# A change to a kernel

A Trainium2 kernel in raw Bass. Each change is traced through the code before it is run; then its result is given, and at the end why.

## The inputs

From the reference program:

~~~python
kernel_name = 'mk_audio_tower_d2_tok_audfeat512_r4_db443b'
~~~

The reference program's inputs, by name, type and shape:

~~~text
x: float32 [8, 4096, 128]
L0_tok_W: float32 [1, 128]
L0_tok_b: float32 [1]
L0_attn_ln_w: float32 [128]
L0_attn_Wc: float32 [128, 64]
L0_attn_Wqkv: float32 [64, 384]
L0_attn_Wreso: float32 [64, 16]
L0_attn_qn_w: float32 [32]
L0_attn_kn_w: float32 [32]
L0_attn_Wg: float32 [64, 128]
L0_attn_head_decay: float32 [4]
L0_attn_temperature: float32 [1]
L0_attn_Wp: float32 [128, 128]
L0_attn_mem_w: float32 [128]
L0_ffn_Wr: float32 [128, 8]
L0_ffn_br: float32 [8]
L0_ffn_W1: float32 [8, 128, 512]
L0_ffn_b1: float32 [8, 512]
L0_ffn_W2: float32 [8, 512, 128]
L0_ffn_b2: float32 [8, 128]
L1_attn_video_embeds: float32 [128, 64, 128]
L1_attn_Wq: float32 [128, 128]
L1_attn_bq: float32 [128]
L1_attn_Wk: float32 [128, 128]
L1_attn_bk: float32 [128]
L1_attn_Wv: float32 [128, 128]
L1_attn_bv: float32 [128]
L1_attn_Wo: float32 [128, 128]
L1_attn_bo: float32 [128]
L1_ffn_router_w: float32 [128, 8]
L1_ffn_w1: float32 [8, 128, 512]
L1_ffn_b1: float32 [8, 512]
L1_ffn_w2: float32 [8, 512, 128]
L1_ffn_b2: float32 [8, 128]
L1_ffn_gamma: float32 [8, 128]
L1_ffn_beta: float32 [8, 128]
~~~

## The kernel

This version passes the check below. Parts that the changes do not touch are left out, as marked.

~~~python
from contextlib import ExitStack
import numpy as np
import concourse.bass as bass
from concourse import mybir
F32 = mybir.dt.float32
F32R = mybir.dt.float32r
BF16 = mybir.dt.bfloat16
I32 = mybir.dt.int32
U32 = mybir.dt.uint32
ALU = mybir.AluOpType
ACT = mybir.ActivationFunctionType
X = mybir.AxisListType.X
ds = bass.ds
P = 128
B, S, D = 8, 4096, 128
BLOCK, TOP = 128, 16
L = S // BLOCK * TOP
N = B * L
G = N // P
# ... lines 20 to 23 left out
E, F = 8, 512
FC = F // P
VID, FR, H1, DH1 = 128, 64, 2, 64
KEYS = VID * FR
KC = 512
VC = KC // FR
NKC = KEYS // KC
# ... lines 31 to 37 stand in the diff
def shape_constants():
    p = np.arange(P)
    block = np.zeros((P, H0, V1))
    for h in range(H0):
        block[h * DH0:(h + 1) * DH0, h] = 1.0
    pos = np.arange(TB)[None, :] * P + p[:, None]
    inv = (1.0 / np.float32(10000.0) ** (np.arange(0, DH0, 2, dtype=np.float32) / DH0)).astype(np.float32)
    ang = pos[..., None].astype(np.float32) * inv
    e = np.arange(E)
    def row(v):
        return np.broadcast_to(np.asarray(v, np.float64).reshape(1, -1), (P, np.size(v)))
    cols = {
        "ident": np.eye(P),
        "causal": (p[None, :] >= p[:, None]) * 1.0,
        "before": (p[:, None] < p[None, :]) * 1.0,
        "headblock": block.reshape(P, -1),
        "cos": np.concatenate([np.cos(ang), np.cos(ang)], -1).reshape(P, -1),
        "sin": np.concatenate([-np.sin(ang), np.sin(ang)], -1).reshape(P, -1),
# ... lines 56 to 62 stand in the diff
        "lane": row(np.arange(P)),
        "token1": np.arange(G)[None, :] * P + p[:, None] + 1.0,
        "spare": (np.arange(SLOT_TILES[2])[None, :] % E) * P + p[:, None],
    }
    at, off = {}, 0
    for k, v in cols.items():
        at[k] = slice(off, off + v.shape[1])
# ... lines 70 to 72 left out
class Steps:
    def __init__(self, engine, semaphore):
        self.engine, self.semaphore, self.base, self.k = engine, semaphore, 0, 0
    def mark(self, instruction):
        instruction.then_inc(self.semaphore, 1)
        self.k += 1
    def wait(self):
        self.engine.wait_ge(self.semaphore, self.base + self.k)
    def wait_apart(self, mark):
        self.wait()
        self.engine.memset(mark, 0.0)
    def then(self, instruction):
        self.mark(instruction)
        self.wait()
    def turn(self, i, per):
        self.outer, self.per = self.base + self.k, per
        self.base, self.k = self.outer + i * per, 0
    def end(self, turns):
        assert self.k == self.per, (self.k, self.per)
        self.base, self.k = self.outer + turns * self.per, 0
class Kept:
    def __init__(self, nc, ctx, has):
        def sb(n, s, d=F32):
            return ctx.enter_context(nc.sbuf_tensor(n, s, d))
# ... lines 97 to 100 left out
        self.values = sb("values", [P, H1, KEYS // P, DH1])
# ... lines 102 to 108 left out
        self.result_dram = {k: nc.dram_tensor(f"result{k}", [SPARE + k * N, D], F32).ap() for k in SLOT_TILES}
    def const(self, name):
        return self.consts[:, AT[name]]
# ... lines 112 to 121 left out
def clear_semaphores(nc, first, last):
    with nc.Block() as block:
        @block.gpsimd
        def _(pool):
            pool.sem_clear(range(first.num, last.num + 1))
class LayerNorm:
    def __init__(self, nc, ctx, phase, scale=1.0, eps=LN_EPS):
        sb, _, sem = allocators(nc, ctx, phase)
        self.scale, self.eps = scale, eps
        self.stats, self.mv = sb("stats", [P, G, 6]), sb("mv", [P, G, 2])
        self.square, self.root = sb("square", [P, G]), sb("root", [P, G])
        self.steps, self.square_ready, self.root_ready = sem("norm_steps"), sem("square_ready"), sem("root_ready")
    def roots(self, pool, K):
        for b in range(B):
            part = slice(b * TB, (b + 1) * TB)
            pool.wait_ge(self.square_ready, b + 1)
            inverse_root(pool, K, self.root[:, part], self.square[:, part]).then_inc(self.root_ready, 1)
    def batches(self, dve, hidden, rows, ready, ring=B, used=None, after=None):
        for b in range(B + 1):
            if b < B:
                for g in range(b * TB, (b + 1) * TB):
                    dve.bn_stats(self.stats[:, g, :], hidden[:, g, :]).then_inc(self.steps, 1)
            if b > 0:
                dve.wait_ge(self.root_ready, b)
                if used and b > ring:
                    dve.wait_ge(used, b - ring)
                for g in range((b - 1) * TB, b * TB):
                    ins = dve.tensor_scalar(rows[:, g % (ring * TB), 0:D], hidden[:, g, :], self.mv[:, g, 0:1], self.root[:, g:g + 1],
                                            ALU.subtract, ALU.mult)
                ins.then_inc(ready, 1)
            if b < B:
                dve.wait_ge(self.steps, b * 2 * TB + TB)
                for g in range(b * TB, (b + 1) * TB):
                    dve.bn_aggr(self.mv[:, g, :], self.stats[:, g, :]).then_inc(self.steps, 1)
                dve.wait_ge(self.steps, (b + 1) * 2 * TB)
                part = slice(b * TB, (b + 1) * TB)
                dve.tensor_scalar(self.square[:, part], self.mv[:, part, 1], self.scale, self.eps, ALU.mult, ALU.add).then_inc(self.square_ready, 1)
            if after:
                after(b)
def select_and_project(nc, a, K):
    with ExitStack() as ctx:
        sb, ps, sem = allocators(nc, ctx, "select")
# ... lines 164 to 173 left out
        rows = sb("rows", [P, 2, TOP], U32)
# ... lines 175 to 197 left out
        ident = K.const("ident")
        per_token = [P, 2 * CT, D]
        with nc.Block() as block:
# ... lines 201 to 280 left out
            def _(act):
# ... lines 282 to 307 left out
                def chunk(c, s, ahead):
# ... lines 309 to 312 left out
                    for h in range(H1):
                        act.wait_ge(keys_ready, c * H1 + h + 1)
                        act.activation(K.keys[:, ds(c * KC + h * KEYS, KC)], psK[:, h, :], ACT.Identity,
                                       bias=bk2[:, h:h + 1]).then_inc(key_highs, 1)
# ... lines 317 to 346 left out
def retention(nc, a, K):
    with ExitStack() as ctx:
        sb, _, sem = allocators(nc, ctx, "retention")
        qk = sb("qk", [P, G, 2 * D])
        params = sb("params", [P, G, H0, 4])
        square = sb("square", [P, B * TB * 2 * H0])
# ... lines 353 to 366 left out
        rows_in = [sem(f"values_gates_in{i}") for i in range(2)]
# ... lines 368 to 375 left out
        ident = K.const("ident")
# ... lines 377 to 443 left out
                        steps.then(dve.tensor_tensor(cld[:, 0].rearrange("p (i h) -> p i h", i=TB), K.const("steps")[:, :, None].to_broadcast([P, TB, H0]),
                                                     rate[:, 0:1, :].to_broadcast([P, TB, H0]), ALU.mult))
# ... lines 446 to 511 left out
                    def turn_rows(b):
                        pe.wait_ge(xn_ready, b + 1)
                        if b > 1:
                            pe.wait_ge(xnT_copied, b - 1)
                        for i in range(TB):
                            mm = pe.transpose(psT[:, b % 2, i * P:(i + 1) * P], rows[:, (b % RING) * TB + i, :], ident)
                        mm.then_inc(xnT_ready, 1)
# ... lines 519 to 546 left out
        with ExitStack() as inner:
# ... lines 548 to 550 left out
            values = sb2("values", [P, 2, TB, H0, V1])
            swap = sb2("swap", [P, TB * 2 * D])
            turn = sb2("turn", [P, TB * 2 * D])
# ... lines 554 to 560 left out
            ms, root = sb2("ms", [P, 2, 2]), sb2("root", [P, 2, 2])
# ... lines 562 to 571 left out
            with nc.Block() as block:
# ... lines 573 to 580 left out
                def _(pool):
# ... lines 582 to 601 left out
                    def add_rows(p):
                        pool.wait_ge(y_read, p + 1)
                        rows = K.hidden[:, tile_of(p, 0):tile_of(p, 2), :]
# ... lines 605 to 647 left out
                def _(dve):
# ... lines 649 to 685 left out
                    def divide(p):
# ... lines 687 to 694 left out
                        dve.tensor_tensor(o[:].rearrange("p t (h d) -> p t h d", h=H0), acc[:, :, :, 0:DH0],
                                          den[:, 1, :, :, None].to_broadcast([P, 2, H0, DH0]), ALU.mult).then_inc(o_done, 1)
# ... lines 697 to 702 left out
                    def mask(p):
# ... lines 704 to 706 left out
                        dve.tensor_tensor(probs[:, p % 2], psS[:, :, 0:2 * P].rearrange("p h (t l) -> p h t l", t=2),
                                          K.const("causal")[:, None, None, :].to_broadcast([P, H0, 2, P]), ALU.mult).then_inc(probs_ready, 1)
                    def keep_states(b):
# ... lines 710 to 712 left out
                        dve.tensor_tensor(states[:], psW[:, 0:(TB - 1) * H0 * V1].rearrange("p (c n) -> p c n", c=TB - 1),
                                          K.const("headblock")[:, None, :].to_broadcast([P, TB - 1, H0 * V1]), ALU.mult).then_inc(states_ready, 1)
                    def finish(p):
                        dve.wait_ge(y_ready, p + 1)
                        dve.wait_ge(gr_ready, p + 1)
                        dve.tensor_tensor(gr[:, p % 2].rearrange("p t d -> p (t d)"), psO[:, 1], gr[:, p % 2].rearrange("p t d -> p (t d)"), ALU.mult).then_inc(y_read, 1)
# ... lines 719 to 810 left out
                        if 0 <= k - 3 < HALVES:
                            turn_o(k - 3)
        clear_semaphores(nc, s_const, norm.root_ready)
def route_and_mix(nc, a, K, top, out=None):
    last = top == 2
    if last:
# ... lines 817 to 823 stand in the diff
        sb, ps, sem = allocators(nc, ctx, phase)
        ident = K.const("ident")
        w1 = sb("w1", [P, E, F])
        w2 = sb("w2", [P, E, FC, D])
        b1 = sb("b1", [P, FC, E])
# ... lines 829 to 835 stand in the diff
        weights_landed = 16 * ((2 if last else 0) + 3 + FC)
        with ExitStack() as inner:
            sbr, psr, _ = allocators(nc, inner, phase + "route")
            norm = LayerNorm(nc, inner, phase + "norm")
            normed = sbr("normed", [P, G, width])
            router = sbr("router", [P, E])
            router_bias = sbr("router_bias", [P, E])
            normT = sbr("normT", [P, 2, L])
            logits = sbr("logits", [P, G, E])
            picked = [sbr(f"picked{k}", [P, G, E]) for k in range(top)]
            work, equal = sbr("work", [P, G, E]), sbr("equal", [P, G, E])
            peak = sbr("peak", [P, 2, G])
# ... lines 848 to 859 stand in the diff
            tile_of, lane_of = sbr("tile_of", [P, top * G]), sbr("lane_of", [P, top * G])
            lane_hot, tile_token = sbr("lane_hot", [P, HOTS, PART, P], F32R), sbr("tile_token", [P, HOTS, PART, tiles], F32R)
            token1, filled = sbr("token1", [P, tiles]), sbr("filled", [P, tiles])
            psT = psr("psT", [P, 2, L])
            psR = psr("psR", [P, 512])
            psC, psN = psr("psC", [P, 512]), psr("psN", [P, 512])
# ... lines 866 to 872 left out
            with nc.Block() as block:
                @block.sync
                def _(sp):
                    sp.dma_start(router[:], a[names["router"]]).then_inc(router_in, 16)
                    if last:
                        sp.dma_start(gamma[:].rearrange("p e d -> p (e d)"), everywhere(a["L1_ffn_gamma"].rearrange("e d -> (e d)"), E * D)).then_inc(weights_in, 16)
                        sp.dma_start(beta[:].rearrange("p e d -> p (e d)"), everywhere(a["L1_ffn_beta"].rearrange("e d -> (e d)"), E * D)).then_inc(weights_in, 16)
                    else:
                        sp.dma_start(router_bias[:], everywhere(a["L0_ffn_br"], E)).then_inc(router_in, 16)
                    sp.dma_start(w1[:], a[names["w1"]].rearrange("e d f -> d e f")).then_inc(weights_in, 16)
                    sp.dma_start(w2[:], a[names["w2"]].rearrange("e (c p) d -> p e c d", p=P)).then_inc(weights_in, 16)
                    sp.dma_start(b2[:].rearrange("p e d -> p (e d)"), everywhere(a[names["b2"]].rearrange("e d -> (e d)"), E * D)).then_inc(weights_in, 16)
# ... lines 885 to 890 left out
                    for q in range(4):
                        part = slice(q * (G // 4), (q + 1) * (G // 4))
                        sp.wait_ge(norm_ready, 2 * (q + 1))
                        sp.dma_start(table[:, part, :], normed[:, part, :]).then_inc(table_out, 16)
                    sp.wait_ge(table_out, 64)
                @block.scalar
                def _(act):
                    act.nop().then_inc(normT_copied, 2)
                    for b in range(B):
                        act.wait_ge(normT_ready, b + 1)
                        act.wait_ge(logits_ready, b + 1)
                        act.activation(normT[:, b % 2, :], psT[:, b % 2, :], ACT.Copy).then_inc(normT_copied, 1)
# ... lines 903 to 909 left out
                def _(pe):
                    pe.wait_ge(router_in, 16 if last else 32)
                    pe.nop().then_inc(logits_ready, 2)
                    def turn_rows(b):
                        pe.wait_ge(norm_ready, b + 1)
                        pe.wait_ge(normT_copied, b + 1)
                        for i in range(TB):
                            mm = pe.transpose(psT[:, b % 2, i * P:(i + 1) * P], normed[:, b * TB + i, 0:D], ident)
                        mm.then_inc(normT_ready, 1)
                    def rate(b):
                        pe.wait_ge(normT_copied, b + 3)
                        for i in range(TB):
                            g = b * TB + i
                            mm = pe.matmul(psR[:, g * E:(g + 1) * E], normT[:, b % 2, i * P:(i + 1) * P], router[:], start=True, stop=True,
                                           skip_group_check=True)
# ... lines 925 to 947 left out
                def _(dve):
# ... lines 949 to 952 left out
                    steps.mark(dve.tensor_copy(before[:], K.const("before")))
                    steps.mark(dve.memset(all_ones[:], 1.0))
                    norm.batches(dve, K.hidden, normed, norm_ready)
                    dve.wait_ge(router_in, 16 if last else 32)
# ... lines 957 to 971 left out
                    if last:
                        dve.tensor_tensor(picks[:], picked[0][:], picked[1][:], ALU.add).then_inc(picks_ready, 1)
                        dve.tensor_tensor(share[:, 0, :], peak[:, 1, :], peak[:, 0, :], ALU.subtract).then_inc(peaks_apart, 1)
                        dve.wait_ge(gates_exped, 1)
                        steps.then(dve.tensor_scalar(place[:], share[:, 1, :], 1.0, None, ALU.add))
                        steps.then(dve.reciprocal(share[:, 0, :], place[:]))
                        steps.then(dve.tensor_tensor(share[:, 1, :], share[:, 1, :], share[:, 0, :], ALU.mult))
                        dve.tensor_copy(normed[:, :, D], share[:, 0, :]).then_inc(shares_kept, 1)
                        dve.tensor_tensor(normed[:, :, D + 1], share[:, 1, :], share[:, 0, :], ALU.subtract).then_inc(shares_kept, 1)
# ... lines 981 to 994 stand in the diff
                        steps.then(dve.tensor_tensor(equal[:], picked[k][:], work[:], ALU.mult))
                        steps.then(dve.tensor_reduce(place[:], equal[:], X, ALU.add))
                        steps.then(dve.tensor_copy(slots[:, k * G:(k + 1) * G], place[:]))
                    steps.mark(dve.tensor_scalar(digits[:, 0, :], slots[:], 7, None, ALU.logical_shift_right))
                    steps.then(dve.tensor_scalar(digits[:, 1, :], slots[:], P - 1, None, ALU.bitwise_and))
                    steps.mark(dve.tensor_copy(tile_of[:], digits[:, 0, :]))
                    steps.then(dve.tensor_copy(lane_of[:], digits[:, 1, :]))
                    for i in range(parts):
                        if i >= HOTS:
                            dve.wait_ge(hots_used, i - HOTS + 1)
                        for j in range(PART):
                            c = i * PART + j
                            dve.tensor_scalar(tile_token[:, i % HOTS, j, :], K.const("lane")[:, 0:tiles], tile_of[:, c:c + 1],
# ... lines 1008 to 1015 stand in the diff
                    spare = K.const("spare")[:, 0:tiles]
                    dve.wait_ge(hots_used, parts)
                    steps.then(dve.tensor_copy(token1[:], psI[:, 0, 0:tiles]))
                    if last:
                        steps.mark(dve.tensor_scalar(second[:], psI[:, 1, 0:tiles], 1.0, None, ALU.min))
                        steps.then(dve.tensor_tensor(token1[:], psI[:, 1, 0:tiles], token1[:], ALU.add))
                    steps.mark(dve.tensor_scalar(source[:], token1[:], -1.0, 0.0, ALU.add, ALU.max))
                    steps.then(dve.tensor_scalar(filled[:], token1[:], 1.0, None, ALU.min))
                    if last:
                        steps.then(dve.scalar_tensor_tensor(token1[:], second[:], float(N), token1[:], ALU.mult, ALU.add))
                    steps.then(dve.scalar_tensor_tensor(token1[:], token1[:], float(SPARE - 1), spare, ALU.add, ALU.subtract))
                    steps.then(dve.tensor_tensor(token1[:], token1[:], filled[:], ALU.mult))
                    steps.then(dve.tensor_tensor(target[:], token1[:], spare, ALU.add))
        with ExitStack() as inner:
# ... lines 1030 to 1202 stand in the diff
            back_in, added, stored = [sem(f"back_in{q}") for q in range(4)], sem("added"), sem("stored")
            QT = G // 4
            with nc.Block() as block:
                @block.sync
                def _(sp):
                    for q in range(4):
                        part = slice(q * QT, (q + 1) * QT)
                        for k in range(top):
                            tokens = K.result_dram[top][SPARE + k * N:SPARE + (k + 1) * N, :].rearrange("(g p) d -> p g d", p=P)
                            sp.dma_start(back[:, k, part, :], tokens[:, part, :]).then_inc(back_in[q], 16)
                    if last:
                        rows_out = out.rearrange("b (i p) d -> p (b i) d", p=P)
                        for q in range(4):
                            part = slice(q * QT, (q + 1) * QT)
                            sp.wait_ge(added, top * (q + 1))
                            sp.dma_start(rows_out[:, part, :], K.hidden[:, part, :]).then_inc(stored, 16)
                        sp.wait_ge(stored, 64)
                @block.vector
                def _(dve):
                    for q in range(4):
                        part = slice(q * QT, (q + 1) * QT)
                        dve.wait_ge(back_in[q], 16 * top)
                        for k in range(top):
                            rows = K.hidden[:, part, :]
                            dve.tensor_tensor(rows, rows, back[:, k, part, :], ALU.add).then_inc(added, 1)
                            dve.wait_ge(added, q * top + k + 1)
def cross_attention(nc, a, K):
    with ExitStack() as ctx:
        sb, ps, sem = allocators(nc, ctx, "cross")
        ident = K.const("ident")
# ... lines 1233 to 1236 left out
        with ExitStack() as inner:
            sbn, psn, _ = allocators(nc, inner, "crossnorm")
            norm = LayerNorm(nc, inner, "crossnorm")
            rows = sbn("rows", [P, G, D])
            psT = psn("psT", [P, 2, L])
            tail_set = sem("tail_set")
            with nc.Block() as block:
# ... lines 1244 to 1259 left out
                def _(act):
                    act.nop().then_inc(normT_copied, 2)
                    with act.Fori(0, B // 2) as it:
                        for s in range(2):
                            b = it * 2 + s
                            act.wait_ge(normT_ready, b + 1)
                            act.activation(qT[:, ds(b * L, L)], psT[:, s, :], ACT.Copy).then_inc(normT_copied, 1)
        with ExitStack() as inner:
# ... lines 1268 to 1285 left out
            PAIRS = (0, 1)
# ... lines 1287 to 1314 left out
            with nc.Block() as block:
                @block.tensor
                def _(pe):
                    def project(h, cols):
                        pe.matmul(psQ[:], K.wq2[:, h, :], qT[:, cols], start=True, stop=True).then_inc(q_ready, 1)
                    def logits(n, h, key, j):
# ... lines 1321 to 1323 left out
                        pe.matmul(psL[:, j, :], q_low[h][:, tile], K.keys[:, ds(key, KC)], start=False, stop=(SHIFTED_BY[j] != "TensorE"),
                                  skip_group_check=True).then_inc(logits_ready, 1)
                    def shift(n, pair):
                        units = [j for j in (2 * pair, 2 * pair + 1) if SHIFTED_BY[j] == "TensorE"]
                        if units:
                            pe.wait_ge(maxima_ready, 2 * n + (pair + 1))
                        for j in units:
                            pe.matmul(videos(psL[:, j, :]), K.ident_r[:], maxima[:, j, :, None].to_broadcast([P, VC, FR]),
                                      start=False, stop=True, skip_group_check=True).then_inc(shifted, 1)
# ... lines 1333 to 1340 left out
                    def mix(n, run, parity, first):
# ... lines 1342 to 1345 left out
                        for k in range(SUB):
                            part = slice((k % 2) * DH1, (k % 2 + 1) * DH1)
# ... lines 1348 to 1379 left out
                def _(dve):
# ... lines 1381 to 1389 left out
                    def subtract(n, parity, pair, reused):
# ... lines 1391 to 1422 left out
                def _(act):
# ... lines 1424 to 1426 left out
                    def exponentials(n, parity, pair):
                        for j in (2 * pair, 2 * pair + 1):
# ... lines 1429 to 1435 left out
                            else:
                                act.wait_ge(maxima_ready, 2 * n + (pair + 1))
                                for v in range(VC):
                                    video = slice(v * FR, (v + 1) * FR)
                                    ins = act.activation(into[:, video], psL[:, j, video], ACT.Exp, bias=maxima[:, j, v:v + 1].bitcast(F32))
# ... lines 1441 to 1446 left out
                    def keep_run(b, h):
                        act.wait_ge(chunks_mixed, index(b, h, NKC))
                        act.activation(head_sums[h][:, ds(b * L, L)].rearrange("p (side r) -> p side r", side=2),
                                       psA[:].rearrange("p (r side) -> p side r", side=2), ACT.Copy,
                                       scale=1.0 / VID).then_inc(run_copied, 1)
# ... lines 1452 to 1540 left out
        K = Kept(nc, ctx, a)
# ... lines 1542 to 1562 left out
~~~

## The check

Each version is built for the chip and then run in the instruction-level simulator with its race detector on. The run must end, and the outputs must be finite and agree with the reference within bounds. A version can fail by a data race, a semaphore race, a deadlock, NaN or inf, wrong values, a read of memory that it has not written, or a refusal by the build. The simulator fills memory that was never written with NaN and refuses most reads of bytes that still belong to an earlier tile.

## Change 1, to the kernel above

~~~diff
--- before.py
+++ after.py
@@ -31,7 +31,8 @@
 SUB = KC // P
 SPARE = E * P
 ROW = {1: D, 2: D + 2}
-SLOT_TILES = {1: G + E, 2: 2 * G + E}
+PAIRS = {k: (k * N + E * (2 * P - 1)) // (2 * P) for k in (1, 2)}
+SLOT_TILES = {k: 2 * PAIRS[k] for k in (1, 2)}
 LN_EPS, RMS_EPS = 1e-5, 1e-6
 LOGIT_SCALE = float(DH1) ** -0.5
 BIG = 1e30
@@ -56,7 +57,7 @@
         "steps": pos + 1.0,
         "blockrow": np.stack([p * BLOCK, (p + P) * BLOCK], 1),
         "descend": row(E - e),
-        "tiles128": row(np.arange(G) * P),
+        "pairs256": row(np.arange(G // 2) * 2 * P),
         "earlier": row((e[None, :] < e[:, None]) * 1.0),
         "minus_half": np.full((P, 1), -0.5),
         "token": np.arange(G)[None, :] * P + p[:, None],
@@ -817,7 +818,7 @@
         names = {"router": "L1_ffn_router_w", "w1": "L1_ffn_w1", "b1": "L1_ffn_b1", "w2": "L1_ffn_w2", "b2": "L1_ffn_b2"}
     else:
         names = {"router": "L0_ffn_Wr", "w1": "L0_ffn_W1", "b1": "L0_ffn_b1", "w2": "L0_ffn_W2", "b2": "L0_ffn_b2"}
-    tiles = SLOT_TILES[top]
+    tiles, pairs_of_tiles = SLOT_TILES[top], PAIRS[top]
     width = ROW[top]
     phase = f"moe{top}"
     with ExitStack() as ctx:
@@ -829,7 +830,7 @@
         b2 = sb("b2", [P, E, D])
         source, target = sb("source", [P, tiles], U32), sb("target", [P, tiles], U32)
         second = sb("second", [P, tiles])
-        owner = sb("owner", [1, tiles], I32)
+        owner = sb("owner", [1, pairs_of_tiles], I32)
         if last:
             gamma, beta = sb("gamma", [P, E, D]), sb("beta", [P, E, D])
         router_in, weights_in, bias_set = sem("router_in"), sem("weights_in"), sem("bias_set")
@@ -848,12 +849,12 @@
             share = sbr("share", [P, 2, G])
             picks = sbr("picks", [P, G, E], BF16)
             before, all_ones = sbr("before", [P, P], BF16), sbr("all_ones", [P, P], BF16)
-            many = sbr("many", [P, E, G])
+            many = sbr("many", [P, E, G // 2])
             count, first, end = sbr("count", [P, E]), sbr("first", [P, E]), sbr("end", [P, E])
             pairs = sbr("pairs", [P, E, E])
             place = sbr("place", [P, G])
-            passed = sbr("passed", [1, tiles, E])
-            tile_expert = sbr("tile_expert", [1, tiles])
+            passed = sbr("passed", [1, pairs_of_tiles, E])
+            tile_expert = sbr("tile_expert", [1, pairs_of_tiles])
             PART, HOTS = 4, 2
             parts = top * G // PART
             slots, digits = sbr("slots", [P, top * G], U32), sbr("digits", [P, 2, top * G], U32)
@@ -981,14 +982,14 @@
                     else:
                         dve.tensor_copy(picks[:], picked[0][:]).then_inc(picks_ready, 1)
                     dve.wait_ge(ranks_ready, 1)
-                    steps.then(dve.tensor_tensor(many[:], psN[:, 0:E, None].to_broadcast([P, E, G]),
-                                                 K.const("tiles128")[:, None, :].to_broadcast([P, E, G]), ALU.is_gt))
+                    steps.then(dve.tensor_tensor(many[:], psN[:, 0:E, None].to_broadcast([P, E, G // 2]),
+                                                 K.const("pairs256")[:, None, :].to_broadcast([P, E, G // 2]), ALU.is_gt))
                     steps.then(dve.tensor_reduce(count[:], many[:], X, ALU.add))
                     steps.then(dve.tensor_tensor(pairs[:], count[:, None, :].to_broadcast([P, E, E]),
                                                  K.const("earlier").rearrange("p (e f) -> p e f", e=E), ALU.mult))
                     steps.then(dve.tensor_reduce(first[:], pairs[:], X, ALU.add))
                     steps.then(dve.tensor_tensor(end[:], first[:], count[:], ALU.add))
-                    steps.then(dve.tensor_scalar(first[:], first[:], float(P), None, ALU.mult))
+                    steps.then(dve.tensor_scalar(first[:], first[:], float(2 * P), None, ALU.mult))
                     steps.then(dve.tensor_tensor(work[:], psC[:, 0:G * E].rearrange("p (g e) -> p g e", e=E),
                                                  first[:, None, :].to_broadcast([P, G, E]), ALU.add))
                     for k in range(top):
@@ -1008,8 +1009,8 @@
                                               K.const("token1")[:, c % G:c % G + 1], ALU.is_equal, ALU.mult).then_inc(tokens_ready, 1)
                         dve.tensor_tensor(lane_hot[:, i % HOTS], K.const("lane")[:, None, :].to_broadcast([P, PART, P]),
                                           lane_of[:, i * PART:(i + 1) * PART, None].to_broadcast([P, PART, P]), ALU.is_equal).then_inc(lanes_ready, 1)
-                    steps.then(dve.tensor_tensor(passed[:], K.const("lane")[0:1, 0:tiles, None].to_broadcast([1, tiles, E]),
-                                                 end[0:1, None, :].to_broadcast([1, tiles, E]), ALU.is_ge))
+                    steps.then(dve.tensor_tensor(passed[:], K.const("lane")[0:1, 0:pairs_of_tiles, None].to_broadcast([1, pairs_of_tiles, E]),
+                                                 end[0:1, None, :].to_broadcast([1, pairs_of_tiles, E]), ALU.is_ge))
                     steps.then(dve.tensor_reduce(tile_expert[:], passed[:], X, ALU.add))
                     steps.then(dve.tensor_scalar(tile_expert[:], tile_expert[:], float(E - 1), None, ALU.min))
                     steps.then(dve.tensor_copy(owner[:], tile_expert[:]))
@@ -1030,173 +1031,197 @@
             sbe, pse, _ = allocators(nc, inner, phase + "mix")
             RING = 8
             assert RING <= E
+            W = 2 * P
             rows = sbe("rows", [P, RING, width])
-            KEEP = 4 if last else 2
-            rowsT = sbe("rowsT", [P, KEEP, P])
+            KEEP = 3
+            rowsT = sbe("rowsT", [P, KEEP, W])
             w1_tile = sbe("w1_tile", [P, 2, F])
-            hidT = sbe("hidT", [P, 2, F])
+            hidT = sbe("hidT", [P, 2, FC, W])
             result = sbe("result", [P, RING, D])
-            stats, mv = sbe("stats", [P, 6]), sbe("mv", [P, 2, 2])
-            square, root, pause = sbe("square", [P, 2]), sbe("root", [P, 2]), sbe("pause", [P, 1])
-            inverse, scale = sbe("inverse", [P, 1]), sbe("scale", [P, 2])
+            stats, mv = sbe("stats", [P, 2, 6]), sbe("mv", [P, 2, 2, 2])
+            square, root = sbe("square", [P, 2, 2]), sbe("root", [P, 2, 2])
+            inverse, scale = sbe("inverse", [P, 2, 2]), sbe("scale", [P, 4, 2])
             psX = pse("psX", [P, 2, 512])
-            psH, psY = pse("psH", [P, 2, F]), pse("psY", [P, 2, 512])
+            psH, psY = pse("psH", [P, 2, FC, W]), pse("psY", [P, 2, 512])
             rows_in = [sem(f"rows_in{i}") for i in range(RING)]
             result_out = [sem(f"result_out{i}") for i in range(RING)]
             rowsT_ready, rowsT_copied, w1_copied = sem("rowsT_ready"), sem("rowsT_copied"), sem("w1_copied")
             hid_ready, hidT_done = sem("hid_ready"), sem("hidT_done")
             mixed_ready, mixed_used, result_ready, mix_steps = sem("mixed_ready"), sem("mixed_used"), sem("result_ready"), sem("mix_steps")
-            square_ready, root_ready = sem("mix_square_ready"), sem("mix_root_ready")
-            turns = tiles // RING
-            MARKS = 6 if last else 0
-            def experts(engine, first, n):
-                _, values = nc.values_load_multi_w_load_instructions(owner[0:1, ds(first, n)], engines=(engine.engine,),
+            square_ready, root_ready, normed_ready, rows_used = (sem(n) for n in ("mix_square_ready", "mix_root_ready", "mix_normed_ready", "rows_used"))
+            def slot(u, i):
+                return (2 * u + i) % RING
+            def expert(engine, u):
+                _, values = nc.values_load_multi_w_load_instructions(owner[0:1, u:u + 1], engines=(engine.engine,),
                                                                      min_val=0, max_val=E - 1,
                                                                      skip_runtime_bounds_check_because="the counts are held to 0 to E - 1 where they are made")
-                return list(values)
+                return list(values)[0]
             with nc.Block() as block:
                 @block.gpsimd
                 def _(pool):
                     def gather(t):
                         pool.indirect_dma_start(rows[:, t % RING, :], None, K.normed_dram[top],
                                                 bass.IndirectOffsetOnAxis(ap=source[:, t:t + 1], axis=0)).then_inc(rows_in[t % RING], 16)
+                    def scatter(u):
+                        for t in (2 * u, 2 * u + 1):
+                            if last:
+                                pool.wait_ge(result_ready, t + 1)
+                            elif t % 2 == 0:
+                                pool.wait_ge(mixed_used, u + 1)
+                            pool.indirect_dma_start(K.result_dram[top], bass.IndirectOffsetOnAxis(ap=target[:, t:t + 1], axis=0),
+                                                    result[:, t % RING, :], None).then_inc(result_out[t % RING], 16)
+                    AHEAD = RING // 2
+                    behind = 2 if last else 1
                     for t in range(RING):
                         gather(t)
-                    for t in range(tiles):
-                        pool.wait_ge(result_ready, t + 1)
-                        if t + RING < tiles:
-                            gather(t + RING)
-                        pool.indirect_dma_start(K.result_dram[top], bass.IndirectOffsetOnAxis(ap=target[:, t:t + 1], axis=0),
-                                                result[:, t % RING, :], None).then_inc(result_out[t % RING], 16)
+                    for u in range(pairs_of_tiles + behind):
+                        if u + AHEAD < pairs_of_tiles:
+                            pool.wait_ge(rows_used if last else rowsT_ready, u + 1)
+                            for i in range(2):
+                                gather(2 * (u + AHEAD) + i)
+                        if u >= behind:
+                            scatter(u - behind)
                     for n in range(RING):
-                        pool.wait_ge(result_out[n], 16 * turns)
+                        pool.wait_ge(result_out[n], 16 * len(range(n, tiles, RING)))
                 @block.tensor
                 def _(pe):
-                    def turn_rows(s, turn):
-                        pe.wait_ge(rows_in[s], (turn + 1) * 16)
-                        pe.transpose(psX[:, s % 2, 0:P], rows[:, s, 0:D], ident).then_inc(rowsT_ready, 1)
-                    def first_product(t, s, bank_used):
-                        pe.wait_ge(w1_copied, t + 1)
-                        if bank_used:
-                            pe.wait_ge(hidT_done, t - 1)
+                    def turn_rows(u):
+                        if u > 1:
+                            pe.wait_ge(rowsT_copied, u - 1)
+                        for i in range(2):
+                            pe.wait_ge(rows_in[slot(u, i)], 16 * ((2 * u + i) // RING + 1))
+                            mm = pe.transpose(psX[:, u % 2, i * P:(i + 1) * P], rows[:, slot(u, i), 0:D], ident)
+                        mm.then_inc(rowsT_ready, 1)
+                    def first_product(u):
+                        pe.wait_ge(rowsT_copied, u + 1)
+                        pe.wait_ge(w1_copied, u + 1)
+                        if u > 1:
+                            pe.wait_ge(hidT_done, u - 1)
                         for c in range(FC):
-                            part = slice(c * P, (c + 1) * P)
-                            mm = pe.matmul(psH[:, s % 2, part], w1_tile[:, s % 2, part], rowsT[:, s % KEEP, :],
+                            mm = pe.matmul(psH[:, u % 2, c, :], w1_tile[:, u % 2, c * P:(c + 1) * P], rowsT[:, u % KEEP, :],
                                            start=True, stop=True, skip_group_check=True)
-                        mm.then_inc(hid_ready, 1)
-                    def second_product(t, s, e, bank_used):
-                        pe.wait_ge(hidT_done, t + 1)
-                        if bank_used:
-                            pe.wait_ge(mixed_used if last else result_ready, t - 1)
-                        for c in range(FC):
-                            mm = pe.matmul(psY[:, s % 2, 0:D], hidT[:, s % 2, c * P:(c + 1) * P],
-                                           w2[:].rearrange("p e c d -> p (e c d)")[:, ds(e * (FC * D) + c * D, D)],
-                                           start=(c == 0), stop=(c == FC - 1 and not last))
-                        if last:
-                            mm = pe.matmul(psY[:, s % 2, 0:D], rowsT[:, s % KEEP, :], ident, start=False, stop=True)
+                            if c % 2 == 1:
+                                mm.then_inc(hid_ready, 1)
+                    def second_product(u):
+                        e = expert(pe, u)
+                        pe.wait_ge(hidT_done, u + 1)
+                        if u > 1:
+                            pe.wait_ge(mixed_used, u - 1)
+                        for i in range(2):
+                            part = slice(i * P, (i + 1) * P)
+                            for c in range(FC):
+                                mm = pe.matmul(psY[:, u % 2, part], hidT[:, u % 2, c, part],
+                                               w2[:].rearrange("p e c d -> p (e c d)")[:, ds(e * (FC * D) + c * D, D)],
+                                               start=(c == 0), stop=(c == FC - 1 and not last), skip_group_check=True)
+                            if last:
+                                mm = pe.matmul(psY[:, u % 2, part], rowsT[:, u % KEEP, part], ident, start=False, stop=True, skip_group_check=True)
                         mm.then_inc(mixed_ready, 1)
-                    def turn(first, it, opening, closing):
-                        for s in range(RING):
-                            t = first + s
-                            pe.wait_ge(rowsT_copied, t + 1)
-                            if s < RING - 1:
-                                turn_rows(s + 1, it)
-                            elif not closing:
-                                turn_rows(0, it + 1)
-                            first_product(t, s, s >= 2 or not opening)
-                            if s >= 2 or not opening:
-                                second_product(t - 2, (s - 2) % RING, experts(pe, t - 2, 1)[0], s >= 4 or not opening)
                     pe.wait_ge(weights_in, weights_landed)
-                    turn_rows(0, 0)
-                    turn(0, 0, True, False)
-                    with pe.Fori(1, turns - 1) as it:
-                        turn(it * RING, it, False, False)
-                    turn((turns - 1) * RING, turns - 1, False, True)
-                    second_product(tiles - 2, RING - 2, experts(pe, tiles - 2, 1)[0], True)
-                    second_product(tiles - 1, RING - 1, experts(pe, tiles - 1, 1)[0], True)
+                    turn_rows(0)
+                    for u in range(pairs_of_tiles):
+                        if u + 1 < pairs_of_tiles:
+                            turn_rows(u + 1)
+                        first_product(u)
+                        if u > 0:
+                            second_product(u - 1)
+                    second_product(pairs_of_tiles - 1)
                 @block.scalar
                 def _(act):
-                    def rows_copy(t, s, e):
-                        act.wait_ge(rowsT_ready, t + 1)
-                        act.activation(rowsT[:, s % KEEP, :], psX[:, s % 2, 0:P], ACT.Copy).then_inc(rowsT_copied, 1)
-                        act.activation(w1_tile[:, s % 2, :], w1[:].rearrange("p e f -> p (e f)")[:, ds(e * F, F)], ACT.Copy).then_inc(w1_copied, 1)
-                    def activate(t, s, e, used):
-                        act.wait_ge(hid_ready, t + 1)
-                        if used:
-                            act.wait_ge(mixed_ready, t - 1)
+                    def rows_copy(u):
+                        act.wait_ge(rowsT_ready, u + 1)
+                        act.activation(rowsT[:, u % KEEP, :], psX[:, u % 2, 0:W], ACT.Copy).then_inc(rowsT_copied, 1)
+                    def weights_copy(u, e):
+                        if u > 1:
+                            act.wait_ge(hid_ready, 2 * (u - 1))
+                        act.activation(w1_tile[:, u % 2, :], w1[:].rearrange("p e f -> p (e f)")[:, ds(e * F, F)], ACT.Copy).then_inc(w1_copied, 1)
+                    def activate(u, e):
+                        if u > 1:
+                            act.wait_ge(mixed_ready, u - 1)
                         flat = b1[:].rearrange("p c e -> p (c e)")
                         for c in range(FC):
-                            ins = act.activation(hidT[:, s % 2, c * P:(c + 1) * P], psH[:, s % 2, c * P:(c + 1) * P], ACT.Relu,
-                                                 bias=flat[:, ds(e + c * E, 1)])
+                            if c % 2 == 0:
+                                act.wait_ge(hid_ready, 2 * u + c // 2 + 1)
+                            ins = act.activation(hidT[:, u % 2, c, :], psH[:, u % 2, c, :], ACT.Relu, bias=flat[:, ds(e + c * E, 1)])
                         ins.then_inc(hidT_done, 1)
-                    def deviation(t, s):
-                        if last:
-                            act.wait_ge(square_ready, t + 1)
-                            act.activation(root[:, s % 2:s % 2 + 1], square[:, s % 2:s % 2 + 1], ACT.Sqrt).then_inc(root_ready, 1)
+                    def deviation(u):
+                        act.wait_ge(square_ready, u + 1)
+                        act.activation(root[:, u % 2, :], square[:, u % 2, :], ACT.Sqrt).then_inc(root_ready, 1)
+                    def weigh(u):
+                        for i in range(2):
+                            act.wait_ge(normed_ready, 2 * u + i + 1)
+                            res = result[:, slot(u, i), :]
+                            act.activation(res, res, ACT.Copy, scale=scale[:, u % 4, i:i + 1]).then_inc(result_ready, 1)
                     act.wait_ge(weights_in, weights_landed)
-                    e = experts(act, 0, RING)
-                    rows_copy(0, 0, e[0])
-                    for s in range(1, RING):
-                        rows_copy(s, s, e[s])
-                        activate(s - 1, s - 1, e[s - 1], s >= 3)
-                        if s >= 3:
-                            deviation(s - 3, s - 3)
-                    with act.Fori(1, turns) as it:
-                        for s in range(RING):
-                            t = it * RING + s
-                            e = experts(act, t - 1, 2)
-                            rows_copy(t, s, e[1])
-                            activate(t - 1, s - 1, e[0], True)
-                            deviation(t - 3, s + 1)
-                    e = experts(act, tiles - 1, 1)
-                    activate(tiles - 1, 1, e[0], True)
-                    for s in range(3):
-                        deviation(tiles - 3 + s, s + 1)
+                    e = expert(act, 0)
+                    rows_copy(0)
+                    weights_copy(0, e)
+                    for u in range(pairs_of_tiles):
+                        if u + 1 < pairs_of_tiles:
+                            ahead = expert(act, u + 1)
+                            rows_copy(u + 1)
+                            weights_copy(u + 1, ahead)
+                        activate(u, e)
+                        e = ahead
+                        if last and u >= 2:
+                            deviation(u - 2)
+                        if last and u >= 3:
+                            weigh(u - 3)
+                    if last:
+                        for u in range(pairs_of_tiles, pairs_of_tiles + 3):
+                            if u - 2 < pairs_of_tiles:
+                                deviation(u - 2)
+                            weigh(u - 3)
                 @block.vector
                 def _(dve):
                     steps = Steps(dve, mix_steps)
                     def of_expert(table, e):
                         return table[:].rearrange("p e d -> p (e d)")[:, ds(e * D, D)]
-                    def begin(t, s, e, turn):
-                        res, mixed = result[:, s, :], psY[:, s % 2, 0:D]
-                        dve.wait_ge(mixed_ready, t + 1)
-                        if turn is not None:
-                            dve.wait_ge(result_out[s], turn * 16)
-                        if not last:
-                            dve.tensor_tensor(res, mixed, of_expert(b2, e), ALU.add).then_inc(result_ready, 1)
-                            return
-                        ins = dve.tensor_tensor(res, mixed, of_expert(b2, e), ALU.add)
+                    def begin(u, e):
+                        res = result[:, slot(u, 0):slot(u, 0) + 2, :]
+                        mixed = psY[:, u % 2, 0:W].rearrange("p (i d) -> p i d", i=2)
+                        dve.wait_ge(mixed_ready, u + 1)
+                        if 2 * u >= RING:
+                            for i in range(2):
+                                dve.wait_ge(result_out[slot(u, i)], 16 * ((2 * u + i) // RING))
+                        ins = dve.tensor_tensor(res, mixed, of_expert(b2, e)[:, None, :].to_broadcast([P, 2, D]), ALU.add)
                         ins.then_inc(mixed_used, 1)
-                        dve.wait_ge(mixed_used, t + 1)
-                        steps.mark(dve.bn_stats(stats[:], res))
-                        steps.wait_apart(pause[:])
-                        steps.then(dve.bn_aggr(mv[:, s % 2, :], stats[:]))
-                        dve.tensor_scalar(square[:, s % 2:s % 2 + 1], mv[:, s % 2, 1:2], RMS_EPS, None, ALU.add).then_inc(square_ready, 1)
-                    def finish(t, s, e):
                         if not last:
                             return
-                        res = result[:, s, :]
-                        dve.wait_ge(root_ready, t + 1)
-                        steps.mark(dve.reciprocal(inverse[:], root[:, s % 2:s % 2 + 1]))
-                        steps.mark(dve.scalar_tensor_tensor(scale[:, s % 2:s % 2 + 1], second[:, ds(t, 1)], rows[:, s, D + 1:D + 2], rows[:, s, D:D + 1], ALU.mult, ALU.add))
-                        steps.then(dve.scalar_tensor_tensor(res, res, mv[:, s % 2, 0:1], of_expert(gamma, e), ALU.subtract, ALU.mult))
-                        steps.then(dve.scalar_tensor_tensor(res, res, inverse[:], of_expert(beta, e), ALU.mult, ALU.add))
-                        dve.tensor_scalar(res, res, scale[:, s % 2:s % 2 + 1], None, ALU.mult).then_inc(result_ready, 1)
+                        if u > 3:
+                            dve.wait_ge(result_ready, 2 * (u - 3))
+                        own = scale[:, u % 4, :]
+                        pair = slice(slot(u, 0), slot(u, 0) + 2)
+                        steps.mark(dve.tensor_tensor(own, second[:, 2 * u:2 * u + 2], rows[:, pair, D + 1], ALU.mult))
+                        dve.wait_ge(mixed_used, u + 1)
+                        for i in range(2):
+                            steps.mark(dve.bn_stats(stats[:, i, :], res[:, i, :]))
+                        steps.wait()
+                        dve.tensor_tensor(own, own, rows[:, pair, D], ALU.add).then_inc(rows_used, 1)
+                        if u > 1:
+                            dve.wait_ge(normed_ready, 2 * (u - 1))
+                        for i in range(2):
+                            steps.mark(dve.bn_aggr(mv[:, u % 2, i, :], stats[:, i, :]))
+                        steps.wait()
+                        dve.tensor_scalar(square[:, u % 2, :], mv[:, u % 2, :, 1], RMS_EPS, None, ALU.add).then_inc(square_ready, 1)
+                    def finish(u, e):
+                        dve.wait_ge(root_ready, u + 1)
+                        steps.then(dve.reciprocal(inverse[:, u % 2, :], root[:, u % 2, :]))
+                        for i in range(2):
+                            res = result[:, slot(u, i), :]
+                            steps.mark(dve.scalar_tensor_tensor(res, res, mv[:, u % 2, i, 0:1], of_expert(gamma, e), ALU.subtract, ALU.mult))
+                        steps.wait()
+                        for i in range(2):
+                            res = result[:, slot(u, i), :]
+                            dve.scalar_tensor_tensor(res, res, inverse[:, u % 2, i:i + 1], of_expert(beta, e), ALU.mult, ALU.add).then_inc(normed_ready, 1)
                     dve.wait_ge(weights_in, weights_landed)
-                    e = experts(dve, 0, RING)
-                    for s in range(RING):
-                        begin(s, s, e[s], None)
-                        if s > 0:
-                            finish(s - 1, s - 1, e[s - 1])
-                    with dve.Fori(1, turns) as it:
-                        steps.turn(it - 1, RING * MARKS)
-                        for s in range(RING):
-                            t = it * RING + s
-                            e = experts(dve, t - 1, 2)
-                            begin(t, s, e[1], it)
-                            finish(t - 1, (s - 1) % RING, e[0])
-                    steps.end(turns - 1)
-                    finish(tiles - 1, RING - 1, experts(dve, tiles - 1, 1)[0])
+                    experts = []
+                    for u in range(pairs_of_tiles):
+                        experts.append(expert(dve, u))
+                        begin(u, experts[u])
+                        if last and u >= 1:
+                            finish(u - 1, experts[u - 1])
+                    if last:
+                        finish(pairs_of_tiles - 1, experts[-1])
         with ExitStack() as inner:
             sbb, _, _ = allocators(nc, inner, phase + "back")
             back = sbb("back", [P, top, G, D])
~~~

### Trace

1. Hunks in order.
   - `PAIRS` is added at module level and `SLOT_TILES = 2 * PAIRS`.
   - Constant `tiles128` becomes `pairs256`, with G // 2 columns.
   - `pairs_of_tiles` is introduced, and `owner`, `many`, `passed` and `tile_expert` are resized.
   - Counts are compared with multiples of 256, and `first` is multiplied by 256.
   - The mix phase works on pairs, unrolled. Resized: `rowsT` (3 slots), `hidT`, `stats`, `mv`, `square`, `root`, `inverse`, `scale`, `psH`.
   - New semaphores are `normed_ready` and `rows_used`. Gather and scatter are reordered, and `weigh` moves to ScalarE.

2. Sizes. L = 512, N = 4096, G = 32, E = 8. PAIRS[1] = (4096 + 2040) // 256 = 23 and PAIRS[2] = 10232 // 256 = 39, so tiles are 46 and 78. The sum of ceil(n/256) over 8 experts cannot exceed those floors. Could one expert pass 16 thresholds? `picks` gives it at most 4096 rows, which is 16 pairs, and the thresholds run 0 to 3840. The highest slot is 9983, giving tile 77 after the shift by 7. `lane` has 128 columns and `spare` has 78, so the indices fit. The local `PAIRS = (0, 1)` belongs to another function.

3. Space. Is PSUM over-full? psX takes 2 banks. psH is 2 * 4 * 256 * 4 = 8192 bytes, 4 banks. psY takes 2. That is exactly 8; the routing tiles have left with their ExitStack, and the outer `ps` allocates nothing in the printed lines. SBUF in mix grows by roughly 5 to 6 KiB, but mix holds about 24 KiB, less than routing (`normed` alone is 16640 bytes) or `back` (32 KiB). The outer tiles and constants barely move.

4. PSUM banks. `psH[:, u % 2, c, :]` is 1 KiB, so c = 0, 1 share one bank and c = 2, 3 the next. `hid_ready` rises after c = 1 and c = 3. ScalarE waits for `2 * u + c // 2 + 1` before each pair, so it reads the first bank while PE writes the second. Reuse at u = 2 waits `hidT_done` >= 1. In psY, i = 1's start clears the bank's bits, but group i = 0 is already complete, so nothing is lost. The added identity product with `start=False` belongs to its own group. psY reuse waits `mixed_used` u - 1, which is begin(u - 2). psX reuse waits `rowsT_copied` u - 1.

5. Does `KEEP = 3` let `rows_copy` overwrite a tile still in use? rows_copy(3) writes slot 0, last read by second_product(0). PE order is turn(2), first(1), second(0), turn(3). The Trainium skill's TensorE page says matmuls complete in program order, so `rowsT_ready` >= 4 implies second(0) finished. The same holds for rows_copy(38) against second(35).

6. `w1_tile`: weights_copy(2) waits `hid_ready` >= 2, meaning both increments of first_product(0). `hidT`: activate(2) waits `mixed_ready` >= 1, meaning second_product(0). At the last trip no new `ahead` is loaded, and `e` already holds expert 38. These hold.

7. Gather and scatter. Eight gathers start. At u, gather of 2(u + 4) overwrites pair u's slots. For top 1 it waits `rowsT_ready` u + 1, raised by the second transpose. For top 2 it waits `rows_used` u + 1. Could column D + 1 still be unread? That read is marked and waited by `steps.wait()` before the add that raises `rows_used`; the transposes precede `mixed_ready`. Each `rows_in` slot has one gather in flight: pair 4's gather follows PE's pass of pair 0's wait.

8. `result` reuse: begin(4) waits `result_out` 16 * (8 // 8) = 16 on slots 0 and 1, after scatter 0. For top 2 Pool scatters pair 0 at u = 2, and before that waits `rows_used` 3 and then `result_ready`. The final waits count 6 on slots 0 to 5 and 5 on slots 6 and 7 for 46 tiles, and 10 or 9 for 78. Spare rows repeat every 8 tiles; scatter t follows begin, which waited for scatter t - 8, so DRAM writes to one spare row are ordered.

9. Deadlock, top 2, trip u on ScalarE. rows_copy(u + 1) needs turn(u + 1), at the head of PE's trip u. activate(u) needs second(u - 2), from PE's trip u - 1. deviation(u - 2) needs begin(u - 2), which needs second(u - 2), scatter(u - 6) and weigh(u - 6). weigh(u - 3) needs finish(u - 3), which follows begin(u - 2) and needs deviation(u - 3) from the previous trip. Nothing points forward. The tail runs deviation 37, weigh 36, deviation 38, weigh 37, weigh 38; finish(37) follows begin(38), and finish(38) follows deviation(38). Pool at u needs begin(u), whose scatter(u - 4) was issued two trips earlier. No cycle.

10. Vector hazards. `bn_stats` reads `res` after `mixed_used` u + 1. `bn_aggr` follows `steps.wait()` over both statistics. `square` follows another wait. `own` is read only after its mark is waited. `scale[:, u % 4]` is rewritten only after `result_ready` 2(u - 3), i.e. weigh(u - 4). Does ScalarE see the final `own`? It waits on `normed_ready`, from a later Vector instruction behind several waited steps. The skill calls VectorE strict FIFO, and `norm.batches` likewise signals only its last write, so the order stands. `mv` waits `normed_ready` 2(u - 1). `root` is rewritten after begin(u), behind the waited reciprocal of u - 2. In `finish`, the reciprocal and both first products are waited before the second products.

11. Operands and values. begin has one PSUM input and a broadcast SBUF one; both are [P, 2, 128]. `weigh` is a Copy with a [P, 1] scale, and the skill's ScalarE page allows a per-partition pointer scale. The arithmetic is ((res - mean) * gamma * inverse + beta) * scale as before, with scale = second * column(D + 1) + column(D). The owner of pair j counts `end` <= j, in pair units.

12. Does unrolling exhaust registers? Each engine now makes 23 + 39 loads, against 24 or 25 per phase before. How registers are released is not in the printed lines, nor is the semaphore total after two more names per phase. This stays an unproven risk.

13. No printed line yields a fault. The riskiest new access is ScalarE's in-place `weigh` with the reused `scale`, closed by `normed_ready` 2u + i + 1 and `result_ready` 2(u - 3). The residual doubt is a build refusal from registers. The forecast is a pass.

Verdict before the run: it passes the check (chance of passing: 80 in 100).

### Result

The version passed the check. It also gave the right result on a Trainium2 chip.

## Why change 1 passed

A near version failed with a data race:

~~~text
RaceCondition: Single-core race (core 0)
WRITE(moe2mix_inverse) without proper synchronization with prior op READ(moe2mix_inverse) which is DVE instruction #3043, but this WRITE is only synchronized with DVE instructions through #3042.
[cut]
~~~

From that version to this one:

~~~diff
--- before.py
+++ after.py
@@ -1041,5 +1041,5 @@
             stats, mv = sbe("stats", [P, 2, 6]), sbe("mv", [P, 2, 2, 2])
             square, root = sbe("square", [P, 2, 2]), sbe("root", [P, 2, 2])
-            inverse, scale = sbe("inverse", [P, 2]), sbe("scale", [P, 4, 2])
+            inverse, scale = sbe("inverse", [P, 2, 2]), sbe("scale", [P, 4, 2])
             psX = pse("psX", [P, 2, 512])
             psH, psY = pse("psH", [P, 2, FC, W]), pse("psY", [P, 2, 512])
@@ -1206,5 +1206,5 @@
                     def finish(u, e):
                         dve.wait_ge(root_ready, u + 1)
-                        steps.then(dve.reciprocal(inverse[:], root[:, u % 2, :]))
+                        steps.then(dve.reciprocal(inverse[:, u % 2, :], root[:, u % 2, :]))
                         for i in range(2):
                             res = result[:, slot(u, i), :]
@@ -1213,5 +1213,5 @@
                         for i in range(2):
                             res = result[:, slot(u, i), :]
-                            dve.scalar_tensor_tensor(res, res, inverse[:, i:i + 1], of_expert(beta, e), ALU.mult, ALU.add).then_inc(normed_ready, 1)
+                            dve.scalar_tensor_tensor(res, res, inverse[:, u % 2, i:i + 1], of_expert(beta, e), ALU.mult, ALU.add).then_inc(normed_ready, 1)
                     dve.wait_ge(weights_in, weights_landed)
                     experts = []
~~~

The easiest place to break is the reuse of `inverse` at the tail of the second mixture. The second products of `finish` read `inverse` and raise only `normed_ready`; nothing in `finish` waits for them. Inside the loop the next `begin(u)` does, with `dve.wait_ge(normed_ready, 2 * (u - 1))`, which covers `finish(u - 2)` before `finish(u - 1)` rewrites `inverse`.

After the loop, `finish(38)` follows `finish(37)` with no `begin` between. `begin(38)` waited for 74, so only `finish(36)` is covered. `root_ready` 39 is raised by ScalarE's `deviation(38)`, which needs `square_ready` 39 from `begin(38)`, before `finish(37)`, and which follows `weigh(36)`, whose wait is `normed_ready` 74, so it adds nothing.

With `inverse` as `[P, 2]`, the reciprocal of `finish(38)` overwrites values that the second products of `finish(37)` read. The message names `moe2mix_inverse`, a WRITE after a READ at #3043, synchronized through #3042. Likely #3043 is the first such product and #3042 the last one covered by `steps.wait()`.

With `inverse[:, u % 2, :]`, `finish(38)` writes half 0, last read by `finish(36)`, and 74 covers that. The kernel before the change waited on that read through `steps.then`.

The rule, that a same-engine overwrite on VectorE needs proper synchronization with the earlier read, comes from the message. The near version on a chip: not run.

The trace in hindsight. The forecast rests on steps 2 to 10, whose counts recompute: 23 and 39 pairs, eight banks, `normed_ready` 2(u - 1), `result_ready` 2(u - 3).

The gap is in step 10. It follows `root`, `mv` and `scale` across pairs and notes that the reciprocal is waited before its use, but never asks when `inverse` may be overwritten. Step 9 lists the tail, where `finish(38)` directly follows `finish(37)`, only for deadlock. Step 13 names `weigh` as the riskiest access, while the near version failed at `inverse`.

Step 12's doubt about registers and the semaphore total rested on left-out lines; the build settles it.

To carry over. When a loop's next trip holds the wait that frees a scratch buffer, check the call repeated after the loop, where that trip is missing: here two `finish` calls in a row needed two halves of `inverse` or one more wait.
